# A change to a kernel

A Trainium2 kernel in Tile for eight cores. Each change is traced through the code before it is run; then its result is given, and at the end why.

## The inputs

From the reference program:

~~~python
kernel_name = 'mk_sandwich_d1_jaxref_r8_cbb9bd'
_drawn_inputs = setup_float32
def setup_float32(seed: int=0):
    np.random.seed(seed)
    _w = jnp.asarray
    def _L0_attn_setup():
        import jax, jax.numpy as jnp
        import numpy as np
        B, S, E, H = (2, 256, 512, 32)
        D = E // H
        ROPE_BASE = 10000.0
        MASK_VAL = -66504.0
        def _rope(x, cos, sin):
            x1, x2 = jnp.split(x, 2, axis=-1)
            return jnp.concatenate([x1 * cos - x2 * sin, x2 * cos + x1 * sin], axis=-1)
        key = jax.random.key(0)
        k1, k2, k3, k4, k5 = jax.random.split(key, 5)
        return {'hidden_states': jax.random.normal(k1, (B, S, E), dtype=jnp.float32), 'qkv_w': jax.random.normal(k2, (E, 3 * E), dtype=jnp.float32) * 0.02, 'qkv_b': jax.random.normal(k3, (3 * E,), dtype=jnp.float32) * 0.02, 'out_w': jax.random.normal(k4, (E, E), dtype=jnp.float32) * 0.02, 'out_b': jax.random.normal(k5, (E,), dtype=jnp.float32) * 0.02}
    _L0_attn_in = _L0_attn_setup()
    def _L0_ffn_setup():
        import jax, jax.numpy as jnp
        import numpy as np
        H = 512
        I = 256
        E = 16
        TOPK = 4
        SI = 256
        key = jax.random.key(0)
        ks = jax.random.split(key, 9)
        s = 0.02
        return {'hidden_states': jax.random.normal(ks[0], (2, 256, H), dtype=jnp.float32), 'gate_w': jax.random.normal(ks[1], (E, H), dtype=jnp.float32) * s, 'bias': jnp.zeros((E,), dtype=jnp.float32), 'Wg': jax.random.normal(ks[2], (E, I, H), dtype=jnp.float32) * s, 'Wu': jax.random.normal(ks[3], (E, I, H), dtype=jnp.float32) * s, 'Wd': jax.random.normal(ks[4], (E, H, I), dtype=jnp.float32) * s, 'Sg': jax.random.normal(ks[5], (SI, H), dtype=jnp.float32) * s, 'Su': jax.random.normal(ks[6], (SI, H), dtype=jnp.float32) * s, 'Sd': jax.random.normal(ks[7], (H, SI), dtype=jnp.float32) * s}
    _L0_ffn_in = _L0_ffn_setup()
    _d = {'L0_attn_hidden_states': _L0_attn_in['hidden_states'], 'L0_attn_qkv_w': _L0_attn_in['qkv_w'], 'L0_attn_qkv_b': _L0_attn_in['qkv_b'], 'L0_attn_out_w': _L0_attn_in['out_w'], 'L0_attn_out_b': _L0_attn_in['out_b'], 'L0_ffn_gate_w': _L0_ffn_in['gate_w'], 'L0_ffn_bias': _L0_ffn_in['bias'], 'L0_ffn_Wg': _L0_ffn_in['Wg'], 'L0_ffn_Wu': _L0_ffn_in['Wu'], 'L0_ffn_Wd': _L0_ffn_in['Wd'], 'L0_ffn_Sg': _L0_ffn_in['Sg'], 'L0_ffn_Su': _L0_ffn_in['Su'], 'L0_ffn_Sd': _L0_ffn_in['Sd']}
    _x0 = _d['L0_attn_hidden_states']
    _d['L0_attn_hidden_states'] = jax.random.normal(jax.random.fold_in(jax.random.key(0), 1), (2, 512, 512), dtype=_x0.dtype)
    del _x0
    return _d
def setup_float32(seed=0):
    import zlib
    import numpy as np
    out = dict(_drawn_inputs(seed))
    spreads = {'L0_ffn_bias': (0.0, 0.1)}
    factors = {}
    for name, (base, spread) in spreads.items():
        noise = np.random.default_rng([zlib.crc32(name.encode()), seed]).standard_normal(out[name].shape)
        drawn = base * np.exp(spread * noise) if base else spread * noise
        out[name] = jnp.asarray(drawn.astype(out[name].dtype))
    for name, factor in factors.items():
        out[name] = (out[name] * factor).astype(out[name].dtype)
    return out
def setup_inputs():
    return {k: jnp.asarray(v).astype(jnp.bfloat16) for k, v in setup_float32(0).items()}
~~~

## The kernel

This version passes the check below. Parts that the changes do not touch are left out, as marked.

~~~python
import numpy as np
import ml_dtypes
from concourse import mybir
import concourse.bass as bass
AF = mybir.ActivationFunctionType
ALU = mybir.AluOpType
AX = mybir.AxisListType
ET = mybir.EngineType
BF = mybir.dt.bfloat16
F32 = mybir.dt.float32
ALL = ("core_a", "core_b", "hbm")
GROUPS = [list(range(8))]
# ... lines 13 to 21 left out
def _consts():
    bf = ml_dtypes.bfloat16
    ident = np.eye(128, dtype=np.float32)
# ... lines 25 to 28 left out
    for hb in range(2):
        head = 4 * hb + p // 32
        spread = ((p[:, None] == (16 * head + d)[None, :]) & (d < 16)[None, :]).astype(np.float32)
        src = np.where(d < 8, 16 * head + d + 8, 16 * head + d - 8)
        turn = ((p[:, None] == src[None, :]) & (d < 16)[None, :]) * np.where(d < 8, -1.0, 1.0)[None, :]
        mats += [spread, turn]
    neg = np.where(d == 16, -1.0, 0.0)[:, None]
    cb = np.concatenate([ident] + mats + [ind, neg], axis=1).astype(bf)
# ... lines 37 to 39 left out
    rest = 0.5 * np.concatenate([np.cos(ang).T, np.sin(ang).T], axis=1)
    parts = []
    for _ in range(3):
        parts.append(rest.astype(bf))
        rest = rest - parts[-1].astype(np.float32)
    rep = (np.arange(24)[:, None] % 8 == p[None, :] % 8).astype(bf)
    return cb, np.concatenate([np.concatenate(parts, axis=0), rep], axis=1).astype(bf)
# ... lines 47 to 53 stand in the diff
        st = {"eng": eng, "dur": dur, "ways": [(eng, dur, fn)] + ([alt] if alt else []), "deps": [d for d in deps if d],
              "uses": list(uses), "end": None, "rank": self.rank, "n": len(self.steps)}
        for u in st["uses"]:
            u["left"] += 1
        self.steps.append(st)
        return st
    def start(self, st, eng, free):
        t = free[eng]
        for d in st["deps"]:
            if d["end"] is None:
                return None
            t = max(t, d["end"] + (0.0 if d["eng"] == eng == "PE" else self.LAT))
        for u in st["uses"]:
            if not u["taken"]:
                past = self.tags.setdefault(u["tag"], [])
                if len(past) >= u["cap"]:
                    o = past[-u["cap"]]
                    if o["left"]:
                        return None
                    t = max(t, o["free"] + self.LAT)
# ... lines 74 to 80 stand in the diff
            prio[st["n"]] = st["dur"] + max([prio[q["n"]] + self.LAT for q in succ.get(st["n"], [])], default=0.0)
        free = {e: t0 for e in ("PE", "ACT", "DVE", "POOL", "DMA", "LD", "SP")}
        free.update(over)
        todo = list(self.steps)
        while todo:
            best, by = None, {}
            for st in todo:
                for way in st["ways"]:
                    t = self.start(st, way[0], free)
                    if t is not None:
                        by.setdefault(way[0], []).append((t, st, way))
            assert by, [q["n"] for q in todo]
            for cand in by.values():
                m = min(c[0] for c in cand)
                c = min((c for c in cand if c[0] <= m + 0.05), key=lambda c: (-c[1]["rank"], -prio[c[1]["n"]], c[1]["n"]))
# ... lines 96 to 102 stand in the diff
                if not u["taken"]:
                    u["taken"] = True
                    self.tags[u["tag"]].append(u)
                u["left"] -= 1
                u["free"] = max(u["free"], st["end"])
            todo.remove(st)
            if fn:
                fn()
        return max(st["end"] for st in self.steps if st["eng"] != "DMA"), free["DMA"]
def kernel(tc, ins, outs):
    nc = tc.nc
    V, A, P, T = nc.vector, nc.scalar, nc.gpsimd, nc.tensor
# ... lines 115 to 123 left out
    tab_d = nc.inline_tensor(tab_np, name="tabf")
    pid_s = nc.sync.partition_id()
    b4 = nc.sync.snap((pid_s // 4) * 4)
    own = nc.sync.snap(pid_s)
    hg = nc.sync.snap((pid_s % 4) * 128)
# ... lines 129 to 149 stand in the diff
            if len(names) > 1:
                v = v.rearrange("p (%s) -> p %s" % (" ".join(names), " ".join(names)), **dict(zip(names[1:], shape[2:])))
            return v
        cb = wp.tile([128, 645], BF, name="cb")
# ... lines 154 to 159 left out
        wgn, wun = wgu[:, 0], wgu[:, 1]
        wdn = wp.tile([128, 2, 4, 256], BF, name="wdn")
        wo = wp.tile([128, 4, 512], BF, name="wo")
        gw = wp.tile([16, 512], BF, name="gw")
        gb = wp.tile([64, 16], BF, name="gb")
        ssn = wp.tile([64, 512], BF, name="ssn")
        sdn = wp.tile([64, 256], BF, name="sdn")
        nc.scalar.dma_start(out=cb[:], in_=cb_d[:])
# ... lines 168 to 176 left out
        for e in range(2):
            nc.sync.dma_start(out=wgn[:, e], in_=Wg[e].rearrange("(i p) h -> p i h", p=128))
            nc.sync.dma_start(out=wun[:, e], in_=Wu[e].rearrange("(i p) h -> p i h", p=128))
            nc.sync.dma_start(out=wdn[:, e], in_=Wd[e].rearrange("(k p) i -> p k i", p=128))
        nc.sync.dma_start(out=ssn[0:32, :], in_=Sg[:, :])
        nc.sync.dma_start(out=ssn[32:64, :], in_=Su[:, :])
        nc.sync.dma_start(out=sdn[:], in_=Sd[:, :])
        nc.sync.dma_start(out=wo[:], in_=Wo.rearrange("(k p) n -> p k n", p=128))
        nc.sync.dma_start(out=gw[:], in_=gate_w[:, :])
        nc.sync.dma_start(out=gb[:], in_=gbias[:].partition_broadcast(64))
        ident = cb[:, 0:128]
        spread = (cb[:, 128:256], cb[:, 384:512])
        turn = (cb[:, 256:384], cb[:, 512:640])
        ind = cb[:, 640:644]
# ... lines 191 to 195 left out
        still = wp.tile([128, 512], BF, name="still")
# ... lines 197 to 203 left out
        gwT = wp.tile([128, 4, 16], BF, name="gwT")
        ms = wp.tile([128, 384], BF, name="ms")
        units = [(e, nm, ib) for e in range(2) for nm in "gud" for ib in range(2)]
# ... lines 207 to 212 left out
        mine = {}
        for n, (e, nm, ib) in enumerate(units):
# ... lines 215 to 224 left out
        def gather_unit(n):
            dst, src = (alls, ms[:]) if n == 12 else (every[n], mine[n])
            inc = main.remote_dma_broadcast_einops(dst[:], src, remote_sem=main.sems[n], local_sem=main.sems[17],
                                                   repeat="R p c -> S p R c")
            main.wait_inc(main.sems[n], inc, acquire=[dst[:]])
# ... lines 230 to 239 left out
        def score_tile(hf, pr, ti):
            hb, r0 = pr // 2, 64 * (pr % 2)
            q1 = 256 * hf + 256
            ps = bigt()
# ... lines 244 to 249 left out
        def exp_tile(hf, ps, ti, pts, name=None):
# ... lines 251 to 260 left out
        def weigh(hf, pr, pts, tag=None):
            pv = smt((128, 2, 2, 17), tag=tag)
            for u in range(2):
                for i in range(2):
                    nj = 2 * hf + i + 1
                    for j in range(nj):
                        pt, c, q0 = pts[j]
                        c += 256 * hf + 128 * i - q0
                        T.matmul(pv[:, i, u, :], lhsT=pt[:, u, c:c + 128], rhs=vE[:, j, 2 * pr + u, :],
                                 start=(j == 0), stop=(j == nj - 1))
            return pv
        def normalize(hf, pr, pv, cx):
            rc = dp.tile([128, 2, 2], F32, name="rc")
            V.reciprocal(out=rc[:], in_=pv[:, :, :, 16])
            V.tensor_tensor(out=cx[:, :, 2 * pr:2 * pr + 2, :], in0=pv[:, :, :, 0:16],
                            in1=rc[:].unsqueeze(3).to_broadcast([128, 2, 2, 16]), op=ALU.mult)
        def context(hf):
            return dp.tile([128, 2, 8, 16], BF, name=f"cx{hf}", bufs=1)
        def turn_context(cx):
            cps = smt((128, 2, 128), BF, tag="att0")
            for i in range(2):
                T.transpose(cps[:, i, :], cx[:, i, :, :].rearrange("p h c -> p (h c)"), ident)
# ... lines 283 to 285 left out
        def attention_again():
# ... lines 287 to 290 left out
            P.affine_select(out=mask[:], in_=mask[:], pattern=[[-1, 128]], compare_op=ALU.is_ge, fill=-66504.0, base=0,
                            channel_multiplier=1)
            for i in range(4):
                n = 128 * (i + 1)
                for pr in range(4):
                    hb, r0 = pr // 2, 64 * (pr % 2)
                    ps = bigt()
                    for u in range(2):
                        r = r0 + 32 * u
                        T.matmul(ps[:, u, 0:n], lhsT=qS[r:r + 32, hb, 128 * i:128 * i + 128], rhs=kF[r:r + 32, hb, 0:n],
                                 start=True, stop=False)
                    for u in range(2):
                        T.matmul(ps[:, u, 128 * i:n], lhsT=ident, rhs=mask[:], start=False, stop=True)
                    c0 = 64 * pr + 16
                    V.tensor_reduce(out=mx[:, i, c0:c0 + 33:32], in_=ps[:, :, 0:n], axis=AX.X, op=ALU.max)
            pm = bigt()
            for hb in range(2):
                for i in range(4):
                    T.matmul(pm[:, hb, 128 * i:128 * i + 128], lhsT=mx[:, i, 128 * hb:128 * hb + 128], rhs=ident,
                             start=True, stop=True)
            V.tensor_tensor(out=qS[:], in0=pm[:], in1=qS[:], op=ALU.add)
            cx = context(0)
            for pr in range(4):
                pts = {}
                exp_tile(0, score_tile(0, pr, 1), 1, pts)
# ... lines 316 to 324 stand in the diff
                         alt=("DVE", dve, lambda: V.tensor_copy(out=dst, in_=src())))
            pl.rank = 6
            ld = {}
            prev = None
            for nm, d in (("cb", 2.4), ("x0", 0.8), ("x1", 0.47), ("x2", 0.47), ("x3", 0.47), ("bq", 0.3), ("wk", 0.73), ("wq", 0.73),
                          ("wv", 0.73), ("g0", 0.8), ("u0", 0.8), ("d0", 0.8), ("g1", 0.8), ("u1", 0.8), ("d1", 0.8), ("s", 0.3),
                          ("wo", 1.6), ("gw", 0.1)):
                prev = ld[nm] = S("LD", d, None, [prev])
            def consts():
                V.memset(ones[:], 1.0)
                V.memset(mh[:], -0.5)
                V.memset(still[:], 0.0)
            c0 = S("DVE", 0.5, consts)
            h0 = {}
            def warm_up():
                h0["w"] = smt(tag="tok")
                for _ in range(15):
                    T.matmul(h0["w"][:], lhsT=still[:, 0:128], rhs=still[:], start=True, stop=True)
            wu = S("PE", 5.3, warm_up, [c0], [B("tok")])
# ... lines 344 to 347 left out
            pl.rank = 5
            c2 = S("DVE", 0.8, consts2, [c0])
            ng = S("DVE", 0.1, lambda: V.tensor_copy(out=neg[:], in_=cb[:, 644:645]), [ld["cb"]])
            bt_ = B("big", 2)
            def tabs():
                h0["t"] = bigt()
                for c in range(2):
                    T.matmul(h0["t"][:, c, :], lhsT=tabp[:, 1024:1152], rhs=tabp[:, 512 * c:512 * c + 512], start=True, stop=True)
            tb0 = S("PE", 0.6, tabs, [ld["cb"], wu], [bt_])
            tbc = S("ACT", 1.1, lambda: A.copy(out=tab[:], in_=h0["t"][:]), [tb0], [bt_])
            pl.rank = 6
            xT, flips = [], []
            for q in range(4):
                st, mv = kp.tile([128, 6], F32, name=f"l{q}_st"), kp.tile([128, 2], F32, name=f"l{q}_mv")
                rs, ve = kp.tile([128, 1], F32, name=f"l{q}_rs"), kp.tile([128, 1], F32, name=f"l{q}_ve")
                s1 = S("DVE", 0.6, lambda q=q, st=st: V.bn_stats(out=st[:], in_=xb[:, q, :]), [ld[f"x{q}"]])
                s2 = S("DVE", 0.07, lambda st=st, mv=mv: V.bn_aggr(out=mv[:], in_=st[:]), [s1])
                s3 = S("DVE", 0.07, lambda mv=mv, ve=ve: V.tensor_scalar(out=ve[:], in0=mv[:, 1:2], scalar1=1e-5, scalar2=None,
                                                                         op0=ALU.add), [s2])
                s4 = S("POOL", 0.51, lambda rs=rs, ve=ve: P.tensor_tensor(out=rs[:], in0=ve[:], in1=mh[:], op=ALU.pow), [s3, c0])
                s5 = S("DVE", 0.33, lambda q=q, mv=mv, rs=rs: V.tensor_scalar(
                    out=xn[:, q, :], in0=xb[:, q, :], scalar1=mv[:, 0:1], scalar2=rs[:, 0:1], op0=ALU.subtract, op1=ALU.mult), [s4])
                h, tag = {}, ("att0", "att1")[q % 2]
                b_ = B(tag)
                def flip(q=q, h=h, tag=tag):
                    h["p"] = smt((128, 4, 128), BF, tag=tag)
                    for e in range(4):
                        T.transpose(h["p"][:, e, :], xn[:, q, 128 * e:128 * e + 128], ident)
                s6 = S("PE", 0.3, flip, [s5, ld["cb"]], [b_])
                flips.append(s6)
                xT.append(evac(xnT[:, :, 128 * q:128 * q + 128], lambda h=h: h["p"][:], s6, b_, 0.5, 0.35))
            b_ = B("tok")
            def bias():
                h0["b"] = smt((128, 130), tag="tok")
                for s in range(2):
                    T.matmul(h0["b"][:, s:s + 1], lhsT=bq[:, s, :], rhs=ones[:, 0:1], start=True, stop=True)
                T.matmul(h0["b"][:, 2:130], lhsT=ones[:], rhs=bq[:, 2, :], start=True, stop=True)
            def bias_out():
                V.tensor_copy(out=bc[:], in_=h0["b"][:, 0:2])
                V.tensor_copy(out=bvb[:], in_=h0["b"][:, 2:130])
            bi = S("PE", 0.2, bias, [ld["bq"], c0], [b_])
            bo_ = S("DVE", 0.27, bias_out, [bi], [b_])
            rows, kq = {1: [], 0: []}, {}
            for s in (1, 0):
                b_, hpr = (B("f"), {}) if s else (B("big", 2), {})
                def proj(q, s=s, hpr=hpr):
                    if q == 0:
                        hpr["p"] = smt(tag="f") if s else bigt()[:, 0, :]
                    for k in range(4):
                        T.matmul(hpr["p"][:, 128 * q:128 * q + 128], lhsT=wq[:, k, s, :], rhs=xnT[:, k, 128 * q:128 * q + 128],
                                 start=(k == 0), stop=(k == 3))
                st = None
                for q in range(4):
                    st = S("PE", 0.28, lambda q=q, f=proj: f(q), [xT[q], ld[("wq", "wk")[s]], st], [b_])
                pc = dp.tile([128, 2, 512], BF, name="pc", tag="pc")
                def rot(c, s=s, pc=pc, hpr=hpr):
# ... lines 404 to 409 stand in the diff
                        h2["p"] = bigt()
                    for hb in range(2):
                        T.matmul(h2["p"][:, hb, :], lhsT=(spread, turn)[c][hb], rhs=pc[:, c, :], start=(c == 0), stop=(c == 1))
                r0 = S("PE", 0.53, lambda f=rope: f(0), [pcs[0]], [b2])
                r1 = S("PE", 0.53, lambda f=rope: f(1), [pcs[1], r0], [b2])
                for hb in range(2):
                    if s == 0:
                        e_ = S("ACT", 0.5, lambda hb=hb, h2=h2: A.copy(out=qS[:, hb, :], in_=h2["p"][:, hb, :]), [r1], [b2])
                    else:
# ... lines 419 to 424 stand in the diff
                b_ = B(tag)
                def proj_v(t=t, h=h, tag=tag):
                    h["p"] = smt(tag=tag)
                    for k in range(4):
                        T.matmul(h["p"][:, 0:128], lhsT=xnT[:, k, 128 * t:128 * t + 128], rhs=wq[:, k, 2, :], start=(k == 0), stop=(k == 3))
                if t > 1:
                    pl.rank = 3
                st = S("PE", 0.28, proj_v, [xT[t], ld["wv"]], [b_])
                vs.append(S("DVE", 0.22, lambda t=t, h=h: V.tensor_tensor(
                    out=vE[:, t, :, 0:16], in0=h["p"][:, 0:128].rearrange("p (h c) -> p h c", c=16),
                    in1=bvb[:].rearrange("p (h c) -> p h c", c=16), op=ALU.add), [st, bo_, c2], [b_]))
            pl.rank = 6
# ... lines 437 to 439 left out
            for pr in range(4):
                pn = ("ptd", "pto")[pr // 2]
                pts, h, pb_, b_ = {}, {}, B(pn, 2), B("big", 2)
                hb = pr // 2
                last = S("PE", 0.42, lambda h=h, pr=pr: h.update(p=score_tile(0, pr, 1)), [rows[1][hb], rows[0][hb], last], [b_])
                ex = S("ACT", 0.72, lambda h=h, pts=pts, pn=pn: exp_tile(0, h["p"], 1, pts, pn), [last], [b_, pb_])
                mk = S("POOL", 0.6, lambda pts=pts: mask_tile(0, pts), [ex], [pb_])
                tag = "att%d" % (pr % 2)
                b_ = B(tag)
                pv = S("PE", 0.3, lambda h=h, pr=pr, pts=pts, tag=tag: h.update(v=weigh(0, pr, pts, tag)), [mk] + vs[0:2], [b_, pb_])
                norms.append(S("DVE", 0.25, lambda h=h, pr=pr: normalize(0, pr, h["v"], cx), [pv], [b_]))
            b_ = B("att0")
            tu = S("PE", 0.15, lambda: h0.update(c=turn_context(cx)), norms, [b_])
            turned = S("DVE", 0.22, lambda: copy_context(0, h0["c"]), [tu], [b_])
            pl.rank = 4
            abs_ = [S("DVE", 1.15, lambda s=s, t_=t_: V.tensor_reduce(out=ab[:, s, :], in_=t_[:], axis=AX.X, op=ALU.max,
                                                                     apply_absolute_value=True), rows[s]) for s, t_ in ((1, kF), (0, qS))]
            pb = wp.tile([128, 2], BF, name="pb")
            okh = wp.tile([1, 8], F32, name="okh")
            s1 = S("DVE", 0.1, lambda: V.tensor_tensor(out=pb[:], in0=ab[:, 0, :], in1=ab[:, 1, :], op=ALU.mult), abs_)
            b_ = B("tok")
            def bound():
                h0["bnd"] = smt((1, 8), tag="tok")
                for hb in range(2):
                    T.matmul(h0["bnd"][:, 4 * hb:4 * hb + 4], lhsT=pb[:, hb:hb + 1], rhs=ind, start=True, stop=True)
            s2 = S("PE", 0.1, bound, [s1], [b_])
# ... lines 466 to 515 stand in the diff
                xor = x.rearrange("b (h s j) e -> b j h s e", h=2, s=8)
                for b in range(2):
                    for h in range(2):
                        nc.sync.dma_start(out=xn[32 * b:32 * b + 32, 1 + h, :], in_=xor[b, :, h, bass.ds(own, 1), :])
            st = S("POOL", 0.5, lambda: P.memset(bo_s, 0.0), [flips[0]])
# ... lines 521 to 531 stand in the diff
            gbh = kp.tile([64, 16], F32, name="gbh")
            m4 = [kp.tile([64, 8], F32, name=f"m4_{h}") for h in range(2)]
            def gate_consts():
                V.memset(onesc[:], 1.0)
                V.memset(tiny[:], 0.0)
                V.tensor_scalar(out=gbh[:], in0=gb[:], scalar1=0.5, scalar2=None, op0=ALU.add)
                for h in range(2):
                    V.memset(m4[h][:, 4:8], -3e38)
            def gate_sum():
                ps = hold["gs"] = smt((64, 16), tag="tok")
                for k in range(4):
# ... lines 543 to 560 stand in the diff
            for pr in range(4):
                pts, es = {}, []
                pb_ = [B("pto", 2), B("ptd", 2)]
                for ti in range(2):
                    h, b_ = {}, B("big", 2)
                    sc_ = S("PE", (0.55, 0.42)[ti], lambda h=h, pr=pr, ti=ti: h.update(p=score_tile(1, pr, ti)), [last], uses=[b_])
                    last = sc_
                    es.append(S("ACT", (0.93, 0.72)[ti], lambda h=h, pr=pr, ti=ti, pts=pts: exp_tile(1, h["p"], ti, pts), [sc_] + (exps + es)[-1:],
# ... lines 569 to 576 stand in the diff
            silu_in = S("ACT", 1.4, lambda: A.activation(out=tiny[:], in_=tiny[:], func=AF.Silu), exps + [gs0])
            b_ = B("att0")
            tu = S("PE", 0.15, lambda: hold.update(cps=turn_context(cx)), norms, uses=[b_])
# ... lines 580 to 586 stand in the diff
                rs, ve = kp.tile([p, 1], F32, name=name + "_rs"), kp.tile([p, 1], F32, name=name + "_ve")
                def bn():
                    V.bn_stats(out=st[:], in_=src())
                    V.bn_aggr(out=mv[:], in_=st[:])
                    V.tensor_scalar(out=ve[:], in0=mv[:, 1:2], scalar1=1e-5, scalar2=None, op0=ALU.add)
                a_ = S("DVE", 1.0, bn, deps, uses=uses)
# ... lines 593 to 599 stand in the diff
                hT, xhT, xlT = (kp.tile([128, 4, 64], BF, name=f"{n}{hf}") for n in ("hT", "xhT", "xlT"))
                nb = kp.tile([64, 1], F32, name=f"nb{hf}")
                cr = crs[hf]
                s_cg = S("DVE", 0.15, lambda: V.tensor_copy(out=cg[:].rearrange("p k b c -> p b k c"),
                                                            in_=cr[:].rearrange("p (b k) c -> p b k c", b=2)), [crd[hf]])
                def y_():
                    y = h["y"] = smt((64, 512), tag=tA)
                    T.matmul(y[:], lhsT=row0[:], rhs=bo_s, start=True, stop=False)
                    for k in range(4):
                        T.matmul(y[:], lhsT=cg[:, k, :, :].rearrange("p b c -> p (b c)"), rhs=wo[:, k, :], start=False, stop=(k == 3))
                by = B(tA)
                s_y = S("PE", 1.3, y_, [s_cg], uses=[by])
                mv, rs, s_a, s_p = stats(lambda: h["y"][:], f"lna{hf}", [s_y], [by])
                s_xs = S("DVE", 0.7, lambda: V.scalar_tensor_tensor(out=xs[:], in0=h["y"][:], scalar=rs[:, 0:1], in1=xo[:, hf, :],
                                                                   op0=ALU.mult, op1=ALU.add), [s_p], uses=[by])
                mv2, rs2, s_a2, s_p2 = stats(lambda: xs[:], f"lnb{hf}", [s_xs])
                s_hh = S("DVE", 0.45, lambda: V.tensor_scalar(out=hh[:], in0=xs[:], scalar1=mv2[:, 0:1], scalar2=rs2[:, 0:1],
                                                             op0=ALU.subtract, op1=ALU.mult), [s_p2])
                def flip(src, dst, tag, eng, deps):
                    q, b_ = {}, B(tag)
                    def pe():
                        q["p"] = smt((128, 4, 64), BF, tag=tag)
# ... lines 622 to 631 stand in the diff
                lg0, th, sc, rp, pk = (kp.tile([64, 16], F32, name=f"{n}{hf}") for n in ("lg", "th", "sc", "rp", "pk"))
                m8 = kp.tile([64, 8], F32, name=f"m8{hf}")
                sm4, ri = (kp.tile([64, 1], F32, name=f"{n}{hf}") for n in ("sm4", "ri"))
                cw = kp.tile([64, 16], BF, name=f"cw{hf}")
                cwT = kp.tile([16, 64], BF, name=f"cwT{hf}")
                def lg_():
                    lg = h["lg"] = smt((64, 16), tag=tB)
                    for i, t_ in enumerate((xhT, xlT)):
                        for k in range(4):
                            T.matmul(lg[:], lhsT=t_[:, k, :], rhs=gwT[:, k, :], start=(i == k == 0), stop=(i == 1 and k == 3))
                bl = B(tB)
                s_lg = S("PE", 0.2, lg_, [s_xhT, s_xlT], uses=[bl])
# ... lines 644 to 650 stand in the diff
                    V.tensor_copy(out=m4[hf][:, 0:4], in_=m8[:, 0:4])
                    V.reduce_sum(out=sm4[:], in_=m8[:, 0:4], axis=AX.X)
                    V.match_replace(out=rp[:], in_to_replace=m4[hf][:], in_values=sc[:], imm_value=1e30)
                    V.tensor_scalar(out=sm4[:], in0=sm4[:], scalar1=1e-20, scalar2=None, op0=ALU.add)
                    V.scalar_tensor_tensor(out=pk[:], in0=rp[:], scalar=1e29, in1=sc[:], op0=ALU.is_ge, op1=ALU.mult)
                    V.reciprocal(out=ri[:], in_=sm4[:])
                    V.tensor_scalar(out=cw[:], in0=pk[:], scalar1=ri[:, 0:1], scalar2=None, op0=ALU.mult)
                s_pk = S("DVE", 1.4, pick, [s_th, gs0])
                def cp_():
                    h["cp"] = smt((16, 64), BF, tag=tA)
                    T.transpose(h["cp"][:], cw[:], ident[0:64, 0:64])
                bc_ = B(tA)
                s_cp = S("PE", 0.05, cp_, [s_pk], uses=[bc_])
                s_cT = S("DVE", 0.1, lambda: V.tensor_copy(out=cwT[:], in_=h["cp"][:]), [s_cp], uses=[bc_])
                cwb = [wp.tile([128, 4, 2, 64], BF, name=f"cwb{hf}{q}") for q in range(2)]
                done = []
                for q in range(2):
                    tag, w = (tA, tB)[q], {}
                    def bc2(q=q, tag=tag, w=w):
                        w["p"] = smt((128, 8, 64), tag=tag)
                        for e in range(8):
                            ex = 8 * q + e
                            T.matmul(w["p"][:, e, :], lhsT=cb[0:16, ex:ex + 1].to_broadcast([16, 128]), rhs=cwT[:], start=True,
                                     stop=True)
                    def ev(q=q, w=w):
                        (A.copy if q else V.tensor_copy)(out=cwb[q][:].rearrange("p r a c -> p (r a) c"), in_=w["p"][:])
                    bq_ = B(tag)
                    st = S("PE", 0.27, bc2, [s_cT], uses=[bq_])
# ... lines 679 to 684 stand in the diff
            flat = alls[:].rearrange("p r c -> p (r c)")
            def half(hf):
                pl.rank = (7, 5)[hf]
                hT, s_hT, cwb, s_cw, x1, s_x1 = tokens(hf)
                ftag = ("f", "att0")[hf]
                bf = B(ftag)
                h = {"n": 17}
# ... lines 692 to 706 stand in the diff
                    q, b_ = {}, B("big", 2)
                    sls, zs = kp.tile([128, 128], F32, name=f"sls{hf}"), kp.tile([128, 2, 64], BF, name=f"zs{hf}")
                    def pe():
                        ps = q["p"] = bigt()
                        for gu in range(2):
                            for ib in range(2):
                                for k in range(4):
                                    c = 1536 * ib + 6 * gu + k
                                    T.matmul(ps[:, gu, 64 * ib:64 * ib + 64], lhsT=flat[:, c:c + 1525:12], rhs=hT[:, k, :],
                                             start=(k == 0), stop=(k == 3))
                    st = S("PE", 0.53, pe, [s_hT, last, arrived[12]], uses=[b_])
                    sl = S("ACT", 0.3, lambda: A.activation(out=sls[:], in_=q["p"][:, 0, 0:128], func=AF.Silu), [st, silu_in], uses=[b_])
                    zz = S("DVE", 0.2, lambda: V.tensor_tensor(out=zs[:].rearrange("p i c -> p (i c)"), in0=q["p"][:, 1, 0:128],
                                                               in1=sls[:], op=ALU.mult), [sl], uses=[b_])
                    sums.append(S("PE", 0.27, lambda: down(lambda e, ib, hb: flat[:, 768 * hb + 4 + ib:768 * hb + 767 + ib:6],
                                                           lambda e, ib: zs[:, ib, :], 1), [zz] + first, uses=[bf]))
                def group(a, g):
                    q, b_, bs, bt, bz = {}, B("big", 2), B("sl", 2), B("t", 3), B("z", 3)
                    def pe(gu, half):
                        if gu == half == 0:
                            q["p"] = bigt()
                        for e in (2 * half, 2 * half + 1):
                            for ib in range(2):
                                w_ = WA[a, "gu"[gu], ib]
                                c = 128 * e + 64 * ib
                                for k in range(4):
                                    T.matmul(q["p"][:, gu, c:c + 64], lhsT=w_[:, 4 * g + e, 128 * k:128 * k + 128], rhs=hT[:, k, :],
                                             start=(k == 0), stop=(k == 3))
                    st = None
                    for gu in range(2):
                        for hl in range(2):
                            st = S("PE", 0.53, lambda gu=gu, hl=hl: pe(gu, hl),
                                   [s_hT, st, last] + [arrived.get(6 * a + 2 * gu + ib) for ib in range(2)], uses=[b_])
                    def silu():
                        q["s"] = dp.tile([128, 512], BF, name="slb")
                        A.activation(out=q["s"][:], in_=q["p"][:, 0, :], func=AF.Silu)
                    sl = S("ACT", 0.55, silu, [st, silu_in], uses=[b_, bs])
                    def mul():
                        q["t"] = dp.tile([128, 512], BF, name="tb", bufs=3)
                        V.tensor_tensor(out=q["t"][:], in0=q["p"][:, 1, :], in1=q["s"][:], op=ALU.mult)
                    t_ = S("DVE", 0.6, mul, [st, sl], uses=[b_, bs, bt])
                    def weight():
                        q["z"] = dp.tile([128, 4, 2, 64], BF, name="z", bufs=3)
                        V.tensor_tensor(out=q["z"][:], in0=q["t"][:].rearrange("p (e i c) -> p e i c", e=4, i=2),
                                        in1=cwb[g][:, :, a, :].unsqueeze(2).to_broadcast([128, 4, 2, 64]), op=ALU.mult)
                    z_ = S("DVE", 0.37, weight, [t_, s_cw[g]], uses=[bt, bz])
                    for hl in range(2):
                        sums.append(S("PE", 0.53, lambda hl=hl: down(
# ... lines 755 to 791 left out
~~~

## The check

Each version is built for the chip and then run in the instruction-level simulator with its race detector on. The run must end, and the outputs must be finite and agree with the reference within bounds. A version can fail by a data race, a semaphore race, a deadlock, NaN or inf, wrong values, a read of memory that it has not written, or a refusal by the build. The simulator fills memory that was never written with NaN and refuses most reads of bytes that still belong to an earlier tile. Tile gives a tile its slot at its first write; tiles of one tag take their slots in the order in which the code first writes them, while other ready work may be reordered; a deadlock over slots is found when the kernel is built.

## Change 1, to the kernel above

~~~diff
--- before.py
+++ after.py
@@ -47,7 +47,7 @@
 class Plan:
     LAT = 0.2
     def __init__(self):
-        self.steps, self.tags, self.rank, self.gap = [], {}, 1.0, 0.0
+        self.steps, self.tags, self.rank, self.filler = [], {}, 1.0, None
     def buf(self, tag, cap=1):
         return {"tag": tag, "cap": cap, "left": 0, "free": 0.0, "taken": False}
     def add(self, eng, dur, fn=None, deps=(), uses=(), alt=None):
@@ -74,7 +74,9 @@
         return t
     def run(self, t0, **over):
         succ, prio = {}, {}
+        own = {id(st) for st in self.steps}
         for st in self.steps:
+            st["deps"] = [d for d in st["deps"] if id(d) in own]
             for d in st["deps"]:
                 succ.setdefault(d["n"], []).append(st)
         for st in reversed(self.steps):
@@ -96,7 +98,8 @@
                 if best is None or c[0] < best[0]:
                     best = c
             t, st, (eng, dur, fn) = best
-            self.gap = t - free[eng]
+            if eng == "PE" and self.filler:
+                self.filler(t - free[eng])
             st["eng"], st["dur"] = eng, dur
             st["end"] = free[eng] = t + dur
             for u in st["uses"]:
@@ -129,21 +132,18 @@
     with tc.sbuf_pool(name="w", bufs=1) as wp, tc.sbuf_pool(name="k", bufs=1) as kp, \
             tc.sbuf_pool(name="d", bufs=2) as dp, tc.psum_pool(name="big", bufs=2) as big, \
             tc.psum_pool(name="sm", bufs=1) as sm:
-        plan, turns = [None], [0]
-        def fill(ps):
-            n = min(10, int(plan[0].gap / 0.27 + 0.6)) if plan[0] else 0
-            for _ in range(n):
-                T.matmul(ps, lhsT=still[:, 0:128], rhs=still[:], start=True, stop=True)
+        turns, idle = [0], {}
+        def filler(gap):
+            if idle:
+                for _ in range(min(12, int(gap / 0.27 + 0.3))):
+                    T.matmul(idle["p"], lhsT=still[:, 0:128], rhs=still[:, 0:idle["p"].shape[-1]], start=idle["own"], stop=idle["own"])
         def bigt():
-            t = big.tile([128, 2, 512], F32, name="bigt")
-            fill(t[:, 0, :])
-            return t
+            return big.tile([128, 2, 512], F32, name="bigt")
         def smt(shape=(128, 512), dt=F32, tag=None):
             if tag is None:
                 tag = "att%d" % (turns[0] % 2)
                 turns[0] += 1
             t = sm.tile([128, 512], F32, name="ps_" + tag, tag=tag, bufs=1)
-            fill(t[:])
             v = t[:] if dt == F32 else t[:].bitcast(dt)
             v = v[0:shape[0], 0:int(np.prod(shape[1:]))]
             names = "abc"[:len(shape) - 1]
@@ -316,9 +316,32 @@
                 mask_tile(0, pts)
                 normalize(0, pr, weigh(0, pr, pts), cx)
             copy_context(0, turn_context(cx))
+        def unit(S, B, n, tag, done, loaded=True):
+            e, nm, ib = units[n]
+            src = {"g": wgn, "u": wun, "d": wdn}[nm]
+            if nm == "d":
+                srcs = [src[:, e, k, 128 * ib:128 * ib + 128] for k in range(4)]
+            else:
+                srcs = [src[:, e, ib, 128 * k:128 * k + 128] for k in range(4)]
+            h, b_ = {}, B(tag)
+            def turn_it():
+                h["p"] = smt((128, 4, 128), BF, tag=tag)
+                for k in range(4):
+                    T.transpose(h["p"][:, k, :], srcs[k], ident)
+            st = S("PE", 0.3, turn_it, [ld[nm + str(e)], ld["cb"]], [b_])
+            done.append(st)
+            after = []
+            if e == 1:
+                after = [done[n - 6]] if nm != "d" else done[4:6]
+            elif nm == "d":
+                after = [flips[ib]]
+            dst = mine[n].rearrange("p (k c) -> p k c", c=128)
+            return S("ACT", 0.5, lambda: A.copy(out=dst, in_=h["p"][:]), [st] + after, [b_],
+                     alt=("DVE", 0.35, lambda: V.tensor_copy(out=dst, in_=h["p"][:])))
         oki = wp.tile([1, 1], mybir.dt.int32, name="oki")
         with tc.manual_schedule(engines={ET.PE, ET.Activation, ET.DVE, ET.Pool}):
-            pl = plan[0] = Plan()
+            pl = Plan()
+            pl.filler = filler
             S, B = pl.add, pl.buf
             def evac(dst, src, dep, b_, act, dve):
                 return S("ACT", act, lambda: A.copy(out=dst, in_=src()), [dep], [b_],
@@ -404,6 +427,8 @@
                     V.scalar_tensor_tensor(out=pc[:, c, :], in0=hpr["p"], scalar=bc[:, s:s + 1], in1=tab[:, c, :], op0=ALU.add,
                                            op1=ALU.mult)
                 pcs = [S("DVE", 0.66, lambda c=c, f=rot: f(c), [st, bo_, tbc], [b_]) for c in range(2)]
+                if s:
+                    pcs_k = pcs
                 b2, h2 = B("big", 2), {}
                 def rope(c, h2=h2, pc=pc):
                     if c == 0:
@@ -419,6 +444,11 @@
                         e_ = S("ACT", 0.6, lambda hb=hb, h2=h2: A.activation(out=kF[:, hb, :], in_=h2["p"][:, hb, :], func=AF.Identity,
                                                                              bias=neg[:], scale=1.0), [r1, ng], [b2])
                     rows[s].append(e_)
+            kdone = pcs_k
+            b_ = B("f")
+            def scratch():
+                idle.update(p=smt(tag="f"), own=True)
+            S("PE", 0.01, scratch, kdone, [b_])
             vs = []
             for t in range(4):
                 tag, h = ("att1", "att0")[t % 2], {}
@@ -466,50 +496,11 @@
             s3 = S("DVE", 0.1, lambda: V.tensor_scalar(out=okh[:], in0=h0["bnd"][:], scalar1=60.0, scalar2=None, op0=ALU.is_le), [s2], [b_])
             s4 = S("DVE", 0.1, lambda: V.tensor_reduce(out=oki[:], in_=okh[:], axis=AX.X, op=ALU.min), [s3])
             tps, sent = [], {}
-            for n, (e, nm, ib) in enumerate(units):
-                src = {"g": wgn, "u": wun, "d": wdn}[nm]
-                if nm == "d":
-                    srcs = [src[:, e, k, 128 * ib:128 * ib + 128] for k in range(4)]
-                else:
-                    srcs = [src[:, e, ib, 128 * k:128 * k + 128] for k in range(4)]
-                h, tag = {}, ("tok", "f")[n % 2]
-                b_ = B(tag)
+            for n in range(8):
                 pl.rank = 4.5 if n < 2 else 2
-                def unit(h=h, tag=tag, srcs=srcs):
-                    h["p"] = smt((128, 4, 128), BF, tag=tag)
-                    for k in range(4):
-                        T.transpose(h["p"][:, k, :], srcs[k], ident)
-                st = S("PE", 0.3, unit, [ld[nm + str(e)], ld["cb"]], [b_])
-                tps.append(st)
-                after = []
-                if e == 1:
-                    after = [tps[n - 6]] if nm != "d" else tps[4:6]
-                elif nm == "d":
-                    after = [flips[ib]]
-                w = S("ACT", 0.5, lambda h=h, n=n: A.copy(out=mine[n].rearrange("p (k c) -> p k c", c=128), in_=h["p"][:]), [st] + after,
-                      [b_], alt=("DVE", 0.35, lambda h=h, n=n: V.tensor_copy(out=mine[n].rearrange("p (k c) -> p k c", c=128),
-                                                                           in_=h["p"][:])))
+                w = unit(S, B, n, "tok", tps)
                 if n < 3:
-                    sent[n] = S("DMA", 2.9, None, [S("POOL", 0.1, lambda n=n: gather_unit(n), [w, sent.get(n - 1)])])
-            pl.rank = 1
-            b_ = B("tok")
-            def unit_s():
-                h0["s"] = smt((128, 6, 64), BF, tag="tok")
-                for k in range(4):
-                    T.transpose(h0["s"][:, k, :], ssn[:, 128 * k:128 * k + 128], ident[0:64, 0:64])
-                for ib in range(2):
-                    T.transpose(h0["s"][:, 4 + ib, :], sdn[:, 128 * ib:128 * ib + 128], ident[0:64, 0:64])
-            st = S("PE", 0.3, unit_s, [ld["s"]], [b_])
-            mv_ = ms[:].rearrange("p (c g k) -> p k g c", g=2, k=6)
-            evac(mv_[:, 0:4], lambda: h0["s"][:, 0:4, :].rearrange("p k (g c) -> p k g c", g=2), st, b_, 0.4, 0.3)
-            evac(ms[:].rearrange("p (m k) -> p k m", k=6)[:, 4:6], lambda: h0["s"][:, 4:6, :], st, b_, 0.3, 0.2)
-            b_ = B("tok")
-            def gate_t():
-                h0["g"] = smt((128, 4, 16), BF, tag="tok")
-                for k in range(4):
-                    T.transpose(h0["g"][:, k, :], gw[:, 128 * k:128 * k + 128], ident[0:16, 0:16])
-            st = S("PE", 0.2, gate_t, [ld["gw"]], [b_])
-            S("DVE", 0.1, lambda: V.tensor_scalar(out=gwT[:], in0=h0["g"][:], scalar1=0.5, scalar2=None, op0=ALU.mult), [st], [b_])
+                    sent[n] = S("DMA", 2.9, None, [S("POOL", 0.1, lambda n=n: gather_unit(n), [w, sent.get(n - 2)]), sent.get(n - 1)])
             bo_s, xo = xn[:, 0, :], xn[0:64, 1:3, :]
             def more():
                 nc.sync.dma_start(out=xn[0:1, 0, :], in_=bo.rearrange("(o c) -> o c", o=1))
@@ -521,11 +512,11 @@
             S("SP", 0.1, more, [st] + flips[1:3])
             t_end, d_end = pl.run(8.8, DMA=21.3, ACT=11.0)
         ok = nc.values_load(oki[:, 0:1], engines=(ET.PE, ET.Activation, ET.DVE, ET.Pool), min_val=0, max_val=1)
-        plan[0] = None
         with tc.If(ok == 0):
             attention_again()
         with tc.manual_schedule(engines={ET.PE, ET.Activation, ET.DVE, ET.Pool}):
-            pl = plan[0] = Plan()
+            pl = Plan()
+            pl.filler = filler
             S, B = pl.add, pl.buf
             onesc = kp.tile([128, 64], BF, name="onesc")
             nsgw = kp.tile([64, 16], F32, name="nsgw")
@@ -543,18 +534,44 @@
                     T.matmul(ps[:], lhsT=onesc[:], rhs=gwT[:, k, :], start=(k == 0), stop=(k == 3))
             hold = {}
             gs0 = S("DVE", 0.3, gate_consts)
+            def evac(dst, src, dep, b_, act, dve):
+                return S("ACT", act, lambda: A.copy(out=dst, in_=src()), [dep], [b_],
+                         alt=("DVE", dve, lambda: V.tensor_copy(out=dst, in_=src())))
             b_ = B("tok")
-            gsm = S("PE", 0.1, gate_sum, [gs0], uses=[b_])
+            def gate_t():
+                hold["g"] = smt((128, 4, 16), BF, tag="tok")
+                for k in range(4):
+                    T.transpose(hold["g"][:, k, :], gw[:, 128 * k:128 * k + 128], ident[0:16, 0:16])
+            st = S("PE", 0.2, gate_t, [], [b_])
+            gcp = S("DVE", 0.1, lambda: V.tensor_scalar(out=gwT[:], in0=hold["g"][:], scalar1=0.5, scalar2=None, op0=ALU.mult), [st], [b_])
+            b_ = B("tok")
+            gsm = S("PE", 0.1, gate_sum, [gs0, gcp], uses=[b_])
             gsum = S("DVE", 0.1, lambda: V.tensor_scalar(out=nsgw[:], in0=hold["gs"][:], scalar1=-1.0, scalar2=None, op0=ALU.mult),
                      [gsm], uses=[b_])
+            pl.rank = 3
+            ready = {n: unit(S, B, n, "tok", tps) for n in range(8, 12)}
+            b_ = B("tok")
+            def unit_s():
+                hold["s"] = smt((128, 6, 64), BF, tag="tok")
+                for k in range(4):
+                    T.transpose(hold["s"][:, k, :], ssn[:, 128 * k:128 * k + 128], ident[0:64, 0:64])
+                for ib in range(2):
+                    T.transpose(hold["s"][:, 4 + ib, :], sdn[:, 128 * ib:128 * ib + 128], ident[0:64, 0:64])
+            st = S("PE", 0.3, unit_s, [], [b_])
+            mv_ = ms[:].rearrange("p (c g k) -> p k g c", g=2, k=6)
+            ev_s = [evac(mv_[:, 0:4], lambda: hold["s"][:, 0:4, :].rearrange("p k (g c) -> p k g c", g=2), st, b_, 0.4, 0.3)]
+            ev_s += [evac(ms[:].rearrange("p (m k) -> p k m", k=6)[:, 4:6], lambda: hold["s"][:, 4:6, :], st, b_, 0.3, 0.2)]
             pl.rank = 8
-            def exchange(fn, dur, deps):
+            def exchange(fn, dur, deps, before=()):
                 st = S("POOL", 0.1, fn, deps)
-                return S("DMA", dur, None, [st])
+                return S("DMA", dur, None, [st] + list(before))
+            def gather(n):
+                arrived[n] = exchange(lambda: gather_unit(n), 2.9 if n < 12 else 2.2,
+                                      crd + [arrived.get(n - 2), ready.get(n)] + (ev_s if n == 12 else []), [arrived.get(n - 1)])
             crd = [exchange(lambda: send(0), 0.4, [])]
             arrived = {}
             for n in range(3, 7):
-                arrived[n] = exchange(lambda n=n: gather_unit(n), 2.9, [crd[0], arrived.get(n - 1)])
+                gather(n)
             pl.rank = 6
             cx = context(1)
             exps, norms, last = [], [], None
@@ -569,8 +586,8 @@
                                 uses=[b_, pb_[ti]]))
                 exps += es
                 mk = S("POOL", 0.6, lambda pts=pts: mask_tile(1, pts), [es[1]], uses=[pb_[1]])
-                b_, h = B("att%d" % (pr % 2)), {}
-                pv = S("PE", 0.5, lambda h=h, pr=pr, pts=pts: h.update(p=weigh(1, pr, pts, "att%d" % (pr % 2))), [mk, es[0]],
+                b_, h = B("att0"), {}
+                pv = S("PE", 0.5, lambda h=h, pr=pr, pts=pts: h.update(p=weigh(1, pr, pts, "att0")), [mk, es[0]],
                        uses=[b_] + pb_)
                 norms.append(S("DVE", 0.4, lambda h=h, pr=pr: normalize(1, pr, h["p"], cx), [pv], uses=[b_]))
             tiny = kp.tile([1, 1], F32, name="tiny")
@@ -580,7 +597,7 @@
             turned = S("DVE", 0.22, lambda: copy_context(1, hold["cps"]), [tu], uses=[b_])
             crd.append(exchange(lambda: send(1), 0.4, [turned]))
             for n in range(7, 13):
-                arrived[n] = exchange(lambda n=n: gather_unit(n), 2.9 if n < 12 else 2.2, [crd[1], arrived[n - 1]])
+                gather(n)
             def stats(src, name, deps, uses=()):
                 p, h = 64, {}
                 st, mv = kp.tile([p, 6], F32, name=name + "_st"), kp.tile([p, 2], F32, name=name + "_mv")
@@ -593,7 +610,7 @@
                 return mv, rs, a_, S("POOL", 0.51, lambda: P.tensor_tensor(out=rs[:], in0=ve[:], in1=mh[:p, :], op=ALU.pow), [a_])
             xh, xl, hh = (kp.tile([64, 512], BF, name=n) for n in ("xh", "xl", "hh"))
             def tokens(hf):
-                tA, tB = (("tok", "f"), ("att1", "tok"))[hf]
+                tA, tB = "tok", "att1"
                 h, r = {}, {}
                 cg = kp.tile([128, 4, 2, 32], BF, name=f"cg{hf}")
                 xs = dp.tile([64, 512], F32, name="xs", tag="pc")
@@ -622,10 +639,12 @@
                         for k in range(4):
                             T.transpose(q["p"][:, k, :], src[:, 128 * k:128 * k + 128], ident[0:64, 0:64])
                     st = S("PE", 0.2, pe, deps, uses=[b_])
-                    f = A.copy if eng == "ACT" else V.tensor_copy
-                    return S(eng, 0.25, lambda: f(out=dst[:], in_=q["p"][:]), [st], uses=[b_])
+                    if eng == "DVE":
+                        return S("DVE", 0.25, lambda: V.tensor_copy(out=dst[:], in_=q["p"][:]), [st], uses=[b_])
+                    return evac(dst[:], lambda: q["p"][:], st, b_, 0.3, 0.25)
                 s_hT = flip(hh, hT, tA, "DVE", [s_hh])
-                s_xh = S("ACT", 0.55, lambda: A.copy(out=xh[:], in_=xs[:]), [s_xs])
+                s_xh = S("ACT", 0.55, lambda: A.copy(out=xh[:], in_=xs[:]), [s_xs],
+                         alt=("DVE", 0.35, lambda: V.tensor_copy(out=xh[:], in_=xs[:])))
                 s_xl = S("DVE", 0.6, lambda: V.tensor_tensor(out=xl[:], in0=xs[:], in1=xh[:], op=ALU.subtract), [s_xh])
                 s_xhT = flip(xh, xhT, tB, "ACT", [s_xh])
                 s_xlT = flip(xl, xlT, tB, "ACT", [s_xl])
@@ -644,7 +663,7 @@
                 s_lm = S("DVE", 0.1, lambda: V.scalar_tensor_tensor(out=lg0[:], in0=nsgw[:], scalar=mv2[:, 0:1], in1=h["lg"][:],
                                                                    op0=ALU.mult, op1=ALU.add), [s_lg, gsum, s_a2], uses=[bl])
                 s_th = S("ACT", 0.2, lambda: A.activation(out=th[:], in_=lg0[:], func=AF.Tanh, scale=rs2[:, 0:1]),
-                         [s_lm, s_p2, silu_in])
+                         [s_lm, s_p2])
                 def pick():
                     V.scalar_tensor_tensor(out=sc[:], in0=th[:], scalar=0.5, in1=gbh[:], op0=ALU.mult, op1=ALU.add)
                     V.max(out=m8[:], in_=sc[:])
@@ -679,6 +698,7 @@
                     done.append(S(("DVE", "ACT")[q], 0.6, ev, [st], uses=[bq_]))
                 s_nb = S("DVE", 0.1, lambda: V.scalar_tensor_tensor(out=nb[:], in0=mv[:, 0:1], scalar=-1.0, in1=rs[:], op0=ALU.mult,
                                                                    op1=ALU.mult), [s_p])
+                pl.rank = 1.5
                 s_x1 = S("ACT", 0.6, lambda: A.activation(out=xs[:], in_=xs[:], func=AF.Identity, bias=nb[:], scale=1.0),
                          [s_nb, s_hh, s_xl])
                 return hT, s_hT, cwb, done, xs, s_x1
@@ -692,15 +712,15 @@
                 def down(w, z, n):
                     if h["n"] == 17:
                         h["f"] = smt((128, 8, 64), tag=ftag)
-                    else:
-                        for _ in range(min(10, int(pl.gap / 0.14 + 0.25))):
-                            T.matmul(h["f"][:, 4:8, :], lhsT=still[:, 0:128], rhs=still[:, 0:256], start=False, stop=False)
                     for e in range(n):
                         for ib in range(2):
                             for hb in range(4):
                                 T.matmul(h["f"][:, hb, :], lhsT=w(e, ib, hb), rhs=z(e, ib), start=(h["n"] == 17 and ib == hb == 0),
                                          stop=(h["n"] == 1 and ib == 1 and hb == 3))
                         h["n"] -= 1
+                    idle.clear()
+                    if h["n"]:
+                        idle.update(p=h["f"][:, 4:8, :].rearrange("p a c -> p (a c)"), own=False)
                 sums = []
                 first = s_cw if hf == 0 else [turned] + s_cw
                 def shared():
~~~

### Trace

1. The diff, hunk by hunk.
 - `Plan`: `gap` becomes `filler`. `run` drops dependencies on steps of another plan, and calls `self.filler(t - free[eng])` before each PE step.
 - `fill` leaves `bigt` and `smt`. A new `filler` writes `idle["p"]`.
 - `unit(...)` becomes a function that uses `mine[n]`, `ld`, `flips` and the list `done`.
 - `scratch` takes PSUM tag "f" after the k projection.
 - Plan 1 now turns units 0 to 7 on tag "tok". Units 8 to 11, `unit_s` and `gate_t` (with the writer of `gwT`) move to plan 2.
 - Gather n waits in the plan for n-2 at POOL and for n-1 at DMA.
 - Attention in plan 2 uses "att0" only. `tokens` uses "tok" and "att1" for both halves.
 - Some copies gain a DVE way. `s_th` loses `silu_in`, and `s_x1` gets rank 1.5.
 - `down` loses its own fillers and sets `idle`.

2. Is the scratch tile on "f" legal? `scratch` runs `idle.update(p=smt(tag="f"), own=True)` after `kdone`, the two DVE reads of the k projection. Its shape is (128, 512), so the filler uses `still[:, 0:512]`, one 2 KiB bank of fp32. No later step of plan 1 takes "f", since `unit` is called with "tok". `attention_again` uses att tags. In half 0 the filler runs before `fn`, so the last write to the old tile is emitted before `h["f"] = smt((128, 8, 64), tag=ftag)` and its first matmul. Both writers are on PE, and the Trainium skill's PSUM page states that matmuls start and complete in program order. This closes.

3. Can the filler spoil the accumulator? After the first `down`, `idle["p"]` is columns 256 to 511 of that bank with start False. The sums lie in columns 0 to 255. The first matmul has start True and clears the bank's bits. Later fillers have start False and clear none; `still` is zero, so they write or add zero in columns that the sums do not use. The view `p a c -> p (a c)` of 4 × 64 is contiguous, and its last dimension of 256 matches `still[:, 0:256]`.
 With halves interleaved, every `down` clears `idle` and resets it only while its own `h["n"]` is nonzero. For n = 17, 16, … 1 the last call leaves it empty, so no filler targets a finished accumulator. This closes too.

4. Does the dependency filter lose an order that memory needs? For n = 8, `done[2]` belongs to plan 1 and has already been emitted; for n = 10 and 11 so have `done[4:6]`. `ld` steps have no function: Tile orders the DMA loads by tile access. `ld` and `flips` are bound before any call. `gather` for n = 8 to 11 depends on `ready[n]`, and n = 12 on `ev_s`. Units 3 to 7 are emitted in plan 1. The sources are written first.

5. The gathers: each uses `main.sems[n]` remotely and waits on it. The plan dependencies only order emission, and the same program runs on every core. The local semaphore 17 is shared, as it was; its waits are in lines left out. No new increment appears.

6. Do tags form a cycle? `bl` holds "att1" until `s_lm`, which needs `gsum`, then `gsm`, then "tok". A printed holder of "tok" is `y_` until `s_xs`, `gate_sum` until `gsum`, `bc2` with q = 0 until its copy, or a short transpose until its copy. None of these needs "att1". "att0" is held by half 1 only after `turned`. No cycle is printed.

7. Who writes `gwT` before its first read? The writer is now `gcp` in plan 2, after `gate_t` on "tok". Readers are `gate_sum`, with `[gs0, gcp]`, and `lg_`: `rhs=gwT[:, k, :]`. `lg_` is added by `s_lg = S("PE", 0.2, lg_, [s_xhT, s_xlT], uses=[bl])`. There is no dependency on `gcp`. Only `s_lm` waits for `gsum`. `run` calls `fn()` in planned order, so program order follows the plan. Can `s_lg` be planned before `gcp`?

8. Ranks: `Plan()` starts at 1.0, and `gate_t` and `gcp` are added before `pl.rank = 3`. Units 8 to 11 and `unit_s` have rank 3, the scores 6, the steps of half 0 in `tokens` up to `s_nb` 7. The choice is `key=lambda c: (-c[1]["rank"], ...)` among steps that can start within 0.05. `gate_t` and the five rank-3 steps have no in-plan dependencies and want the same "tok", so their start times are equal. `gate_t` comes after all five.

9. A run by hand with t0 = 0, taking the DMA queue as free:
 - PE does two scores to 0.97. Both "big" slots are then taken, and unit 8 runs 0.97 to 1.27. Its DVE copy ends at 1.82, so "tok" is free for a start at 2.02.
 - A score of the next pair runs 1.88 to 2.43.
 - `crd[0]` ends near 0.7 and `s_cg` near 1.05, so `y_` (rank 7) takes "tok" at 2.43 and ends at 3.73.
 - `stats` runs to 4.93, POOL to 5.64, and `s_xs` 5.84 to 6.54. "tok" opens at 6.74.
 - `s_xh`, the two flips on "att1" and `s_xl` put `s_lg` near 9.3.
 - From 6.74 the "tok" users are units 9, 10 and 11 at about one per microsecond, `hT` of rank 7, then `unit_s`, then `gate_t` near 11 or later.
 So `s_lg` is planned before `gate_t`.

10. How firm is that? The arguments of the second `pl.run` are left out. A later DMA start delays `y_` and lets units through earlier. For `gcp` to precede `s_lg`, about four of the five rank-3 steps would have to pass before `y_`, a delay of several microseconds. In plan 1 DMA starts at 21.3 or later and has three sends of 2.9, so it ends at 30.0 or later; plan 1's PE and ACT work, with loads to about 26.1, ends not much before that. A large delay is possible but not indicated.

11. The result of that order: `lg_` would read `gwT`, allocated in pool `wp`, before any instruction writes it. The version before the change wrote it in plan 1. No other printed line writes `gwT`.

12. Remaining places: `s_th` without `silu_in` changes only the order of table use. `evac` in `flip` copies PSUM to SBUF on ACT or DVE, both legal. `attention_again` does not touch "f". `gate_consts` has rank 1 but DVE is idle at the start.

13. Weighing: the only fault found is the missing order between `gcp` and `s_lg`. It depends on planned times, with the arguments of the second `pl.run` unseen. If the plan falls as traced, the first failure is expected to be a read of the unwritten `gwT`. If the times fall otherwise, the other changes close.

Verdict before the run: it reads memory that it has not written, or goes out of bounds (chance of passing: 40 in 100).

### Result

The version read memory that it had not written, or went out of bounds.

~~~text
concourse.bass_interp.WorkerFailure: Worker process crashed during simulation: 1 (exit code 1), 2 (exit code 1), 3 (exit code 1), 4 (exit code 1), 5 (exit code 1)
Worker 1 raised RuntimeError: Attempt to read data for sbuf tensor gwT_158 (id: 31) accessed memory that's uninitialized
(The other workers' errors are in this exception's `raised`, and on stderr.)
~~~

## Trying a fix

Step 7 found this fault: `gwT_158` in worker 1's message is `gwT`, read by `lg_` before `gcp` writes it. Workers 1 to 5 crashed alike. Adding `gcp` to `s_lg` orders both halves directly; raising the rank of `gate_t` would only make that order probable.

~~~diff
--- before.py
+++ after.py
@@ -660,5 +660,5 @@
                             T.matmul(lg[:], lhsT=t_[:, k, :], rhs=gwT[:, k, :], start=(i == k == 0), stop=(i == 1 and k == 3))
                 bl = B(tB)
-                s_lg = S("PE", 0.2, lg_, [s_xhT, s_xlT], uses=[bl])
+                s_lg = S("PE", 0.2, lg_, [s_xhT, s_xlT, gcp], uses=[bl])
                 s_lm = S("DVE", 0.1, lambda: V.scalar_tensor_tensor(out=lg0[:], in0=nsgw[:], scalar=mv2[:, 0:1], in1=h["lg"][:],
                                                                    op0=ALU.mult, op1=ALU.add), [s_lg, gsum, s_a2], uses=[bl])
~~~

`lg_` is now emitted after `gcp`, whatever the times. Before `s_lg` starts it holds no "att1", and `gate_t` needs only "tok", whose holders never wait for `s_lg` while they hold it, so no cycle arises. The other moved writers, units 8 to 11 and `unit_s`, already precede their gathers through `ready` and `ev_s`. The risk left is a fault hidden behind the early crash, such as a race in the gathers or a new interleaving of the halves. Chance of passing: 77 in 100.

The patched version passed the check.

The pass confirms that the `gcp` dependency cures the fault; no chip ran it. It adds no needless order. "Workers 1 to 5 crashed alike" reads too much: all five show "exit code 1", but the `gwT_158` error is printed for worker 1 alone.

## Why change 1 failed

The deciding rule is in the code: `run` calls `fn()` in planned order, so a missing dependency lets a reader be emitted before the writer. Before the change plan 1 wrote `gwT`, and every reader in plan 2 came later.

The result on a chip would be wrong too: with the matmul emitted before the write, the logits would come from whatever bytes lay in SBUF.

The trace in hindsight. Steps 7 and 8 decided it. Step 9's times were a hand schedule with t0 = 0 and an assumed free DMA queue, and step 10 says that the second `pl.run` arguments are left out; the exact order stayed a guess until the run. The result settles that doubt: a read of `gwT` did come before its write. Steps 2 and 3 on the filler bank and step 6 on tag cycles are supported by the patched version, which passes with the filler lines and the tags unchanged and alters only the dependencies of `s_lg`. Step 5 rested partly on left-out waits for semaphore 17.

To carry over. When a producer moves from an earlier plan into the same plan as its readers, list every reader of the buffer and check that each one depends on the producer, directly or through other steps, not only the reader nearest to it.
